# A change to a kernel

A Trainium2 kernel in raw Bass. Each change is traced through the code before it is run; then its result is given, and at the end why.

## The inputs

From the reference program:

~~~python
kernel_name = 'mk_adaln_d2_jaxref_r8_e24b9f'
~~~

The reference program's inputs, by name, type and shape:

~~~text
L0_attn_x: float32 [4, 1024, 128]
L0_attn_W_dq: float32 [32, 128]
L0_attn_W_uq: float32 [128, 32]
L0_attn_W_dkv: float32 [32, 128]
L0_attn_W_uk: float32 [128, 32]
L0_attn_W_uv: float32 [128, 32]
L0_attn_W_o: float32 [128, 128]
L0_ffn_weight: float32 [128, 128]
L0_ffn_bias: float32 [128]
L0_c: float32 [4, 128]
L0_wmod: float32 [128, 768]
L1_attn_wq: float32 [128, 128]
L1_attn_wk: float32 [128, 128]
L1_attn_wv: float32 [128, 128]
L1_attn_wo: float32 [128, 128]
L1_ffn_gamma: float32 [128]
L1_ffn_beta: float32 [128]
L1_ffn_w_q: float32 [2048, 128]
L1_ffn_keys: float32 [8, 32, 2, 128]
L1_ffn_key_in: float32 [1024, 128]
L1_ffn_key_out: float32 [1024, 128]
L1_c: float32 [4, 128]
L1_wmod: float32 [128, 768]
~~~

## The kernel

This version passes the check below. Parts that the changes do not touch are left out, as marked.

~~~python
from contextlib import ExitStack
import numpy as np
import concourse.bass as bass
from concourse import mybir
F32 = mybir.dt.float32
BF16 = mybir.dt.bfloat16
F16 = mybir.dt.float16
U32 = mybir.dt.uint32
ALU = mybir.AluOpType
ACT = mybir.ActivationFunctionType
AX = mybir.AxisListType
P = 128
B, T, C = 4, 1024, 128
TOK = B * T
NT = TOK // P
TB = T // P
CH = 512
NCH = TOK // CH
NH, DH = 16, 8
QH = 4
NG = NH // QH
L = 32
PARTS = 3
KROWS = PARTS * PARTS * DH
KALL = KROWS + PARTS
TWO_ONES = float(np.uint32(0x3F803F80).view(np.float32))
NEG = -1.0e30
EPS = 1e-5
HS, NK, TOPK = 8, 32, 8
NE = NK * NK
EB = NE // P
class Layout:
    pass
def bcast(ap, axis, n):
    v = ap.unsqueeze(axis)
    shape = list(v.shape)
    shape[axis] = n
    return v.broadcast_to(shape)
def setup(nc, ctx, d, k):
    def sb(name, shape, dt=F32):
        return ctx.enter_context(nc.sbuf_tensor(name, shape, dt))
    k.psum = ctx.enter_context(nc.psum_tensor("psum", [P, 8 * CH], F32))
    k.bank = [k.psum[:, i * CH:(i + 1) * CH] for i in range(8)]
    k.X = sb("X", [P, NT, C])
    k.mod_c = sb("mod_c", [P, 2, 6, B])
    k.gate = sb("gate", [P, NCH, C])
    k.bn_w = sb("bn_w", [P, 2])
    k.w_sim = sb("w_sim", [P, 2 * HS * NK])
    k.key_in_t = sb("key_in_t", [P, EB, P])
    k.key_out = sb("key_out", [P, EB, C])
    k.ident = sb("ident", [P, P])
    k.ident16 = sb("ident16", [P, P], BF16)
    k.identh = sb("identh", [P, P], F16)
    k.mask_a = sb("mask_a", [P, P], BF16)
    k.mask_b = sb("mask_b", [P, P], BF16)
    k.stats = sb("stats", [P, NT, 6])
    k.mean = sb("mean", [P, NT])
    k.rstd = sb("rstd", [P, NT])
    k.tmp = sb("tmp", [P, 4, NT])
    k.half = sb("half", [P, NT])
    k.qs = nc.dram_tensor("q_parts", (PARTS, C, TOK), BF16, kind="Internal").ap()
    k.ks = nc.dram_tensor("k_parts", (PARTS, C, TOK), BF16, kind="Internal").ap()
def setup_attention(nc, ctx, k):
    def sb(name, shape, dt=F32):
        return ctx.enter_context(nc.sbuf_tensor(name, shape, dt))
    k.mod_t = sb("mod_t", [P, 2, B, 4, C])
    k.w_q0 = sb("w_q0", [P, C])
    k.w_k0 = sb("w_k0", [P, C])
    k.w_v0 = sb("w_v0", [P, C])
    k.w_q1 = sb("w_q1", [P, 2, C])
    k.w_k1 = sb("w_k1", [P, 2, C])
    k.w_v1 = sb("w_v1", [P, C])
    k.w_o1 = sb("w_o1", [P, C])
    k.w_f0 = sb("w_f0", [P, C])
    k.bias_t = sb("bias_t", [P, C])
    k.Y = sb("Y", [P, NT + TB, C])
    k.V = sb("V", [P, NT, C])
def weights(nc, d, k):
    with ExitStack() as ctx:
        def sb(name, shape, dt=F32):
            return ctx.enter_context(nc.sbuf_tensor(name, shape, dt))
        def sem(name):
            return ctx.enter_context(nc.semaphore(name))
        c8 = sb("c8", [2 * B, C])
        sil = sb("sil", [P, 4, 2 * B])
        sil_b = sb("sil_b", [P, 2 * B, P])
        wmod = sb("wmod", [P, 2, 6 * C])
        wdq = sb("wdq", [L, C])
        wuq = sb("wuq", [P, L])
        wdkv = sb("wdkv", [L, C])
        wuk = sb("wuk", [P, L])
        wuv = sb("wuv", [P, L])
        wo = sb("wo", [P, C])
        w1 = sb("w1", [P, 4, C])
        wq = sb("wq", [P, 2 * HS, C])
        keys = sb("keys", [P, 2, 2, C])
        keys_t = sb("keys_t", [P, 4, P])
        kin = sb("kin", [P, EB, C])
        brow = sb("brow", [1, C])
        ones1 = sb("ones1", [1, P])
        wuq_t = sb("wuq_t", [L, P])
        wo_t = sb("wo_t", [P, P])
        aq_t = sb("aq_t", [P, C])
        keff_t = sb("keff_t", [L, C])
        veff = sb("veff", [L, C])
        gsign = sb("gsign", [P, 2 * B, 2, C])
        gabs = sb("gabs", [P, 2 * B, C])
        loaded = sem("w_loaded")
        small = sem("w_small")
        consts = sem("w_consts")
        turned = sem("w_turned")
        taken = sem("w_taken")
        e_neg = sem("w_exp")
        chain = sem("w_chain")
        pb = k.bank
        with nc.Block() as block:
            @block.sync
            def _(sp):
                sp.dma_start(c8[0:B, :], d["L0_c"]).then_inc(small, 16)
                sp.dma_start(c8[B:2 * B, :], d["L1_c"]).then_inc(small, 16)
                sp.dma_start(wuq[:, :], d["L0_attn_W_uq"]).then_inc(small, 16)
                sp.dma_start(wo[:, :], d["L0_attn_W_o"]).then_inc(small, 16)
                sp.dma_start(brow[:, :], d["L0_ffn_bias"].rearrange("(a c) -> a c", a=1)).then_inc(small, 16)
                sp.dma_start(wdq[:, :], d["L0_attn_W_dq"]).then_inc(small, 16)
                sp.dma_start(wdkv[:, :], d["L0_attn_W_dkv"]).then_inc(small, 16)
                sp.dma_start(wuk[:, :], d["L0_attn_W_uk"]).then_inc(small, 16)
                sp.dma_start(wuv[:, :], d["L0_attn_W_uv"]).then_inc(small, 16)
                for j, name in enumerate(("wq", "wk", "wv", "wo")):
                    sp.dma_start(w1[:, j, :], d[f"L1_attn_{name}"]).then_inc(small, 16)
                for b in range(B):
                    sp.dma_start(k.X[:, b * TB:(b + 1) * TB, :],
                                 d["L0_attn_x"][b].rearrange("(n p) c -> p n c", p=P)).then_inc(loaded, 16)
            @block.scalar
            def _(act):
                for layer in range(2):
                    act.dma_start(wmod[:, layer, :], d[f"L{layer}_wmod"]).then_inc(loaded, 16)
                for side in range(2):
                    for g in range(2):
                        act.dma_start(keys[:, g, side, :],
                                      d["L1_ffn_keys"][4 * g:4 * g + 4, :, side, :]
                                      .rearrange("h k d -> (h k) d")).then_inc(loaded, 16)
                act.dma_start(kin[:, :, :], d["L1_ffn_key_in"].rearrange("(a b) c -> a b c", b=EB)).then_inc(loaded, 16)
                act.dma_start(k.key_out[:, :, :],
                              d["L1_ffn_key_out"].rearrange("(a b) c -> a b c", b=EB)).then_inc(loaded, 16)
                act.dma_start(wq[:, :, :], d["L1_ffn_w_q"].rearrange("(s p) c -> p s c", p=P)).then_inc(loaded, 16)
                act.dma_start(k.w_f0[:, :], d["L0_ffn_weight"]).then_inc(loaded, 16)
                act.dma_start(k.bn_w[:, 0:1], d["L1_ffn_gamma"].rearrange("(c a) -> c a", a=1)).then_inc(loaded, 16)
                act.dma_start(k.bn_w[:, 1:2], d["L1_ffn_beta"].rearrange("(c a) -> c a", a=1)).then_inc(loaded, 16)
                act.wait_ge(turned, 1)
                nc.scalar.activation(sil[:, 0, :], pb[0][:, 0:2 * B], ACT.Exp, scale=-1.0).then_inc(e_neg, 1)
            @block.gpsimd
            def _(pool):
                nc.gpsimd.memset(k.ident[:, :], 0.0).then_inc(consts, 1)
                nc.gpsimd.memset(k.mask_a[:, :], 0.0).then_inc(consts, 1)
                nc.gpsimd.memset(k.mask_b[:, :], 0.0).then_inc(consts, 1)
                nc.gpsimd.memset(k.half[:, :], -0.5)
                nc.gpsimd.memset(ones1[:, :], 1.0).then_inc(consts, 1)
                pool.wait_ge(consts, 4)
                nc.gpsimd.affine_select(out=k.ident[:, :], in_=k.ident[:, :], compare_op=ALU.not_equal, fill=1.0,
                                        base=0, pattern=[[-1, P]], channel_multiplier=1).then_inc(consts, 1)
                nc.gpsimd.affine_select(out=k.mask_a[:, :], in_=k.mask_a[:, :], compare_op=ALU.is_ge, fill=NEG,
                                        base=0, pattern=[[-1, P]], channel_multiplier=1).then_inc(consts, 1)
                nc.gpsimd.affine_select(out=k.mask_b[:, :], in_=k.mask_b[:, :], compare_op=ALU.is_ge, fill=NEG,
                                        base=0, pattern=[[1, P]], channel_multiplier=-1).then_inc(consts, 1)
            @block.tensor
            def _(pe):
                pe.wait_ge(small, 13 * 16)
                pe.wait_ge(consts, 7)
                nc.tensor.transpose(pb[0][:, 0:2 * B], c8[:, :], k.ident[0:2 * B, 0:2 * B]).then_inc(turned, 1)
                nc.tensor.transpose(pb[1][0:L, 0:P], wuq[:, :], k.ident[:, :])
                nc.tensor.transpose(pb[1][:, P:2 * P], wo[:, :], k.ident[:, :])
                nc.tensor.matmul(pb[1][:, 2 * P:3 * P], ones1[:, :], brow[:, :], start=True, stop=True)
                for j in range(4):
                    last = nc.tensor.transpose(pb[2][:, j * P:(j + 1) * P], w1[:, j, :], k.ident[:, :])
                last.then_inc(turned, 1)
                pe.wait_ge(loaded, 16 * 16)
                for g in range(2):
                    for side in range(2):
                        nc.tensor.transpose(pb[3][:, (2 * g + side) * P:(2 * g + side + 1) * P], keys[:, g, side, :],
                                            k.ident[:, :])
                for b in range(EB):
                    last = nc.tensor.transpose(pb[4 + b // 4][:, (b % 4) * P:(b % 4 + 1) * P], kin[:, b, :],
                                               k.ident[:, :])
                last.then_inc(turned, 1)
                pe.wait_ge(taken, 1)
                nc.tensor.matmul(pb[6][:, 0:C], wdq[:, :], wuq_t[:, :], start=True, stop=True)
                nc.tensor.matmul(pb[6][:, C:2 * C], wuq_t[:, :], wdq[:, :], start=True, stop=True)
                nc.tensor.matmul(pb[6][0:L, 2 * C:3 * C], wuv[:, :], wo_t[:, :], start=True, stop=True).then_inc(turned, 1)
                pe.wait_ge(taken, 2)
                nc.tensor.matmul(pb[7][0:L, 0:C], wuk[:, :], aq_t[:, :], start=True, stop=True)
                nc.tensor.matmul(pb[7][:, 2 * C:3 * C], wdkv[:, :], veff[:, :], start=True, stop=True).then_inc(turned, 1)
                pe.wait_ge(taken, 3)
                nc.tensor.matmul(pb[7][:, C:2 * C], wdkv[:, :], keff_t[:, :], start=True, stop=True).then_inc(turned, 1)
                pe.wait_ge(taken, 4)
                for layer in range(2):
                    for j in range(6):
                        at = (6 * layer + j) * B
                        last = nc.tensor.matmul(pb[0][:, at:at + B], wmod[:, layer, j * C:(j + 1) * C],
                                                sil[:, 3, layer * B:(layer + 1) * B], start=True, stop=True)
                last.then_inc(turned, 1)
                pe.wait_ge(taken, 5)
                for s in range(2 * HS):
                    side, h = s // HS, s % HS
                    last = nc.tensor.matmul(pb[7][:, s * NK:(s + 1) * NK], wq[:, s, :],
                                            keys_t[:, 2 * (h // 4) + side, (h % 4) * NK:(h % 4 + 1) * NK],
                                            start=True, stop=True)
                last.then_inc(turned, 1)
                for layer in range(2):
                    for b in range(B):
                        last = nc.tensor.matmul(pb[1 + (layer * B + b) % 4], sil_b[:, layer * B + b, :],
                                                wmod[:, layer, 2 * C:6 * C], start=True, stop=True)
                        last.then_inc(turned, 1)
                        if layer == 0 and b == B - 1:
                            pe.wait_ge(taken, 10)
            @block.vector
            def _(dve):
                count = [0]
                def link(ins):
                    count[0] += 1
                    ins.then_inc(chain, 1)
                    dve.wait_ge(chain, count[0])
                dve.wait_ge(turned, 2)
                nc.vector.tensor_copy(wuq_t[:, :], pb[1][0:L, 0:P])
                nc.vector.tensor_copy(k.bias_t[:, :], pb[1][:, 2 * P:3 * P])
# ... lines 225 to 233 left out
                nc.vector.tensor_copy(k.ident16[:, :], k.ident[:, :])
# ... lines 235 to 268 left out
                for j in (0, 3):
                    sg = gsign[:, :, j // 3, :]
                    nc.vector.tensor_scalar(sg, mt[:, :, j, :], 0.0, 2.0, ALU.is_ge, ALU.mult)
# ... lines 272 to 281 left out
        last = nc.vector.bn_stats(k.stats[:, bass.ds(n, 1), :].rearrange("p a s -> p (a s)"),
                                  k.X[:, bass.ds(n, 1), :].rearrange("p a c -> p (a c)"))
# ... lines 284 to 307 left out
        self.engine, self.sem, self.count = engine, sem, 0
# ... lines 309 to 314 left out
        last = nc.vector.tensor_scalar(out[:, j, :], k.X[:, bass.ds(tile + j, 1), :].rearrange("p a c -> p (a c)"),
                                       k.mean[:, bass.ds(tile + j, 1)], k.rstd[:, bass.ds(tile + j, 1)],
                                       ALU.subtract, ALU.mult)
    return last
def project(nc, d, k, layer):
    with ExitStack() as ctx:
        def sb(name, shape, dt=F32):
            return ctx.enter_context(nc.sbuf_tensor(f"{name}_{layer}", shape, dt))
        def sem(name):
            return ctx.enter_context(nc.semaphore(f"{name}_{layer}"))
# ... lines 325 to 343 left out
        held = sem("p_held")
# ... lines 345 to 349 left out
        with nc.Block() as block:
# ... lines 351 to 415 left out
                        for j in range(CH // P):
                            ins = nc.tensor.matmul(bank_v[:, j * C:(j + 1) * C], ht[u][:, j * P:(j + 1) * P],
                                                   weight_v[:, :], start=True, stop=True)
                        ins.then_inc(proj_done, 1)
                each(pe, NCH // 2, pair)
            @block.scalar
            def _(act):
                def pair(it, first, last):
                    for u in range(2):
                        act.wait_ge(xt_ready, 2 * it + (u + 1))
                        if not first:
                            act.wait_ge(proj_done, 2 * it + (u - 1))
                        act.sem_inc(held, 1)
                        nc.scalar.activation(ht[u][:, :], k.bank[u], ACT.Identity,
                                             bias=k.mod_c[:, layer, 0, bass.ds(it, 1)],
                                             scale=k.mod_c[:, layer, 1, bass.ds(it, 1)]).then_inc(h_ready, 1)
                        act.wait_ge(proj_done, 2 * it + (u + 1))
                        for w in range(2):
                            if rope:
                                act.wait_ge(full_ready, 4 * it + (2 * u + w + 1))
                            if not first:
                                act.wait_ge(stored[u][w], 16 * it)
                            nc.scalar.activation(parts[u][w][:, 0, :], turn[w][:, 2, :] if rope else bank_q[w],
                                                 ACT.Copy).then_inc(hi_ready, 1)
                        nc.scalar.activation(k.V[:, bass.ds((2 * it + u) * (CH // P), CH // P), :],
                                             bank_v.rearrange("p (n c) -> p n c", c=C), ACT.Copy).then_inc(act_free, 1)
                        for w in range(2):
                            act.wait_ge(rest_ready, 4 * it + (2 * u + w + 1))
                            nc.scalar.activation(parts[u][w][:, 1, :], rest[u][w][:, :], ACT.Copy).then_inc(mid_ready, 1)
                each(act, NCH // 2, pair)
            @block.gpsimd
            def _(pool):
                norm_root(nc, pool, k, var_ready, rstd_ready)
                def pair(it, first, last):
                    for u in range(2):
                        for w in range(2):
                            pool.wait_ge(mid_ready, 4 * it + (2 * u + w + 1))
                            nc.gpsimd.tensor_tensor(parts[u][w][:, 2, :], rest[u][w][:, :], parts[u][w][:, 1, :],
                                                    ALU.subtract).then_inc(parts_ready, 1)
                each(pool, NCH // 2, pair)
PIECES = [(h, max(1, CH // w) if w <= CH // 2 else 1, t, k0, w)
          for t in range(TB)
          for k0, w in [(0, min(CH, (t + 1) * P))] + ([(CH, (t + 1) * P - CH)] if (t + 1) * P > CH else [])
          for h in range(0, QH, max(1, CH // w) if w <= CH // 2 else 1)]
HALF = TB // 2
STEPS = [([(0, 0)], 0)] + [([(TB - j, 0), (j, j * P)], 0) for j in range(1, HALF)] + [([(HALF, HALF * P)], HALF * P)]
NS = len(STEPS)
SHARES = [[(key, c0, c1) for key, col in parts
           for c0, c1 in ((col, min(col + T - key * P, CH)), (max(col, CH), col + T - key * P)) if c0 < c1]
          for parts, _ in STEPS]
RING = 2
JOBS = 2 + len(PIECES) + 1
# ... lines 468 to 477 stand in the diff
def ring_job(n):
    return n + (2 if n >= EARLY else 0)
def attention(nc, k, layer):
    with ExitStack() as ctx:
        def sb(name, shape, dt=F32):
            return ctx.enter_context(nc.sbuf_tensor(f"{name}_{layer}", shape, dt))
        def sem(name):
            return ctx.enter_context(nc.semaphore(f"{name}_{layer}"))
        qop = [sb(f"qop{s}", [P, QH, T], BF16) for s in range(NG)]
        kop = [sb(f"kop{s}", [P, QH, T], BF16) for s in range(NG)]
        vop = [sb(f"vop{s}", [P, TB, QH, 32]) for s in range(2)]
        probs = sb("probs", [P, PBUF, T])
        out_sb = sb("out_sb", [P, T])
        neg_max = sb("neg_max", [P, QH, TB])
        neg_two = sb("neg_two", [P, 2, QH, HALF])
        left = sb("left", [P, QH * TB])
        max_parts = sb("max_parts", [P, PARTS, QH * TB], BF16)
        MAXROWS = PARTS * QH * TB
        max_t = sb("max_t", [MAXROWS, P], BF16)
        recip = sb("recip", [P, 2, TB // 2, QH])
        op_clear = sem("a_op_clear")
        v_clear = sem("a_v_clear")
        loaded = [sem(f"a_loaded{s}") for s in range(NG)]
        v_ready = sem("a_v")
        ring_full = sem("a_ring_full")
        ring_read = sem("a_ring_read")
        small = sem("a_small")
        parts_ready = sem("a_max_parts")
        max_in = sem("a_max_in")
        scored = sem("a_scored")
        exped = sem("a_exped")
        summed = sem("a_summed")
        out_ready = sem("a_out")
        rcp = sem("a_rcp")
        held = sem("a_held")
        score = [k.psum[:, 0:T], k.psum[:, T:2 * T]]
        out_ps = [k.bank[4], k.bank[5]]
        ring = [k.bank[6], k.bank[7]]
        LOADS = 16 * 2 * PARTS * PARTS
        QB = NG
        def job0(it, g):
            return (QB * JOBS) * it + (FIRST_JOBS + JOBS * g), (FIRST_JOBS + JOBS * g) % RING
        with nc.Block() as block:
            @block.sync
            def _(sp):
                def load(batch, g):
                    at = bass.ds(batch * T, T)
                    chans = slice(g * QH * DH, (g + 1) * QH * DH)
                    for i in range(PARTS):
                        for j in range(PARTS):
                            r = PARTS * DH * i + DH * j
                            for op, scratch, part in ((qop, k.qs, i), (kop, k.ks, j)):
                                sp.dma_start(op[g][r:r + DH, :, :],
                                             scratch[part, chans, at].rearrange("(h d) t -> d h t", d=DH)
                                             ).then_inc(loaded[g], 16)
                def store_max(done, g):
                    sp.wait_ge(ring_read, done)
                    sp.dma_start(qop[g][KROWS:KALL, :, :].rearrange("a h (n q) -> a (h n) q", q=P),
                                 max_t[:, :]).then_inc(max_in, 16)
                for g in range(NG - 1):
                    sp.wait_ge(op_clear, g + 1)
                    load(0, g)
                sp.wait_ge(op_clear, NG)
                store_max(FIRST_JOBS, 0)
                def batch(it, last):
                    for g in range(NG):
                        if g == 0 or not last:
                            sp.wait_ge(summed, (QB * NS) * it + (NS * g + 2))
                            sp.sem_inc(held, 1)
                            load(it + (g + NG - 1) // NG, (g + NG - 1) % NG)
                        if g < NG - 1 or not last:
                            store_max(job0(it, g)[0] + JOBS, (g + 1) % NG)
                with sp.Fori(0, B - 1) as it:
                    batch(it, False)
                batch(B - 1, True)
            @block.gpsimd
            def _(pool):
                pool.wait_ge(v_clear, 1)
                def stage(tile, g, s):
                    src = k.V[:, bass.ds(tile, TB), g * QH * DH:(g + 1) * QH * DH]
                    nc.gpsimd.tensor_copy(vop[s][:, :, :, 0:DH],
                                          src.rearrange("p n (h c) -> p n h c", c=DH)).then_inc(v_ready, 1)
                stage(0, 0, 0)
                def batch(it, last):
                    for g in range(NG):
                        if g < NG - 1 or not last:
                            pool.wait_ge(summed, (QB * NS) * it + (NS * g + 2))
                            pool.sem_inc(held, 1)
                            stage(TB * (it + (g + 1) // NG), (g + 1) % NG, (g + 1) % 2)
                with pool.Fori(0, B - 1) as it:
                    batch(it, False)
                batch(B - 1, True)
            @block.vector
            def _(dve):
                for s in range(NG):
                    nc.vector.memset(kop[s][P // 2:KALL, :, :].rearrange("p h t -> p (h t)").bitcast(F32),
                                     TWO_ONES).then_inc(op_clear, 1)
                for s in range(2):
                    last = nc.vector.memset(vop[s][:, :, :, :], 0.0)
                last.then_inc(v_clear, 1)
                nc.vector.memset(out_sb[:, :], 1.0).then_inc(rcp, 1)
                dve.wait_ge(v_clear, 1)
                for s in range(2):
                    nc.vector.memset(vop[s][:, :, :, DH:DH + 1], 1.0)
                def maxima(quad, job, bank0, first, between=None):
                    for n, (h, heads, t, k0, w) in enumerate(PIECES):
                        if between and n == EARLY:
                            between()
                        at = ring_job(n) if between else n
                        dst = (neg_max[:, h:h + heads, t] if t < HALF
                               else neg_two[:, k0 // CH, h:h + heads, t - HALF])
                        dve.wait_ge(ring_full, job + (at + 1))
                        nc.vector.tensor_reduce(dst, ring[(bank0 + at) % RING][:, 0:heads * w]
                                                .rearrange("p (h k) -> p h k", h=heads), AX.X, ALU.max,
                                                negate=True).then_inc(ring_read, 1)
                    dve.wait_ge(ring_read, job + (at + 1))
                    flat = neg_max[:, :, :].rearrange("p h n -> p (h n)")
                    nc.vector.tensor_tensor(neg_max[:, :, HALF:TB], neg_two[:, 0, :, :], neg_two[:, 1, :, :],
                                            ALU.min).then_inc(small, 1)
                    dve.wait_ge(small, 4 * quad + 1)
                    nc.vector.tensor_copy(max_parts[:, 0, :], flat).then_inc(small, 1)
                    dve.wait_ge(small, 4 * quad + 2)
                    nc.vector.tensor_tensor(left[:, :], flat, max_parts[:, 0, :], ALU.subtract).then_inc(small, 1)
                    dve.wait_ge(small, 4 * quad + 3)
                    nc.vector.tensor_copy(max_parts[:, 1, :], left[:, :]).then_inc(small, 1)
                    dve.wait_ge(small, 4 * quad + 4)
                    nc.vector.tensor_tensor(max_parts[:, 2, :], left[:, :], max_parts[:, 1, :],
                                            ALU.subtract).then_inc(parts_ready, 1)
                    dve.wait_ge(ring_full, job + (at + 2))
                    if not first:
                        dve.wait_ge(max_in, 16 * quad)
                    nc.vector.tensor_copy(max_t[:, :], ring[(bank0 + at + 1) % RING][0:MAXROWS, 0:P // 2]
                                          .bitcast(BF16)).then_inc(ring_read, 1)
                def divide(job, bank0, tile, g, count):
                    for m in range(2):
                        view = ring[(bank0 + m) % RING].rearrange("p (n h c) -> p n h c", n=TB // 2, h=QH)
                        dve.wait_ge(ring_full, job + (m + 1))
                        nc.vector.reciprocal(recip[:, m, :, :], view[:, :, :, DH]).then_inc(rcp, 1)
                        dve.wait_ge(rcp, count + (m + 2))
                        dst = k.Y[:, bass.ds(tile + m * (TB // 2), TB // 2), g * QH * DH:(g + 1) * QH * DH]
                        nc.vector.tensor_tensor(dst.rearrange("p n (h c) -> p n h c", c=DH), view[:, :, :, 0:DH],
                                                bcast(recip[:, m, :, :], 3, DH), ALU.mult).then_inc(ring_read, 1)
                maxima(0, 0, 0, True)
                def batch(it, last):
                    for g in range(NG):
                        job, bank0 = job0(it, g)
                        def divide_last(early):
                            divide(job + early, bank0 + early, TB * it + (TB if g else 0), (g + NG - 1) % NG,
                                   (2 * QB) * it + 2 * g)
                        if g < NG - 1 or not last:
                            maxima(QB * it + (g + 1), job, bank0, False, lambda: divide_last(EARLY))
# ... lines 629 to 633 left out
                job, bank0 = job0(B - 1, NG - 1)
                divide(job + 2, bank0, TB * B, NG - 1, 2 * QB * B)
            @block.scalar
            def _(act):
                act.sem_inc(exped, 2)
                act.sem_inc(out_ready, 1)
                def exp(it, g, n):
                    j, h = n // QH, n % QH
                    lo = STEPS[j][1]
                    n += QH * NS * g
                    act.wait_ge(scored, (QB * NS * QH) * it + (n + 1))
                    if h == 0:
                        act.wait_ge(summed, (QB * NS) * it + (NS * g + j + 1))
                    nc.scalar.activation(probs[:, n % PBUF, lo:T], score[n % 2][:, lo:T], ACT.Exp,
                                         scale=float(DH) ** -0.5).then_inc(exped, 1)
                for n in range(LEAD):
                    exp(0, 0, n)
                def batch(it, last):
                    for g in range(NG):
                        for n in range(LEAD, NS * QH):
                            exp(it, g, n)
                        if g < NG - 1 or not last:
                            for n in range(LEAD):
                                exp(it, g + 1, n)
                        act.wait_ge(summed, (QB * NS) * it + (NS * (g + 1) + 2))
                        early = EARLY if g < NG - 1 or not last else 0
                        act.wait_ge(ring_full, job0(it, g)[0] + (early + 2))
                        nc.scalar.activation(out_sb[:, :], k.psum[:, 2 * T:3 * T], ACT.Copy).then_inc(out_ready, 1)
                with act.Fori(0, B - 1) as it:
                    batch(it, False)
                batch(B - 1, True)
            @block.tensor
            def _(pe):
                def form(g, piece, job, bank, first):
                    h, heads, t, k0, w = piece
                    if not first:
                        pe.wait_ge(ring_read, job - 1)
                    for i in range(heads):
                        dst = ring[bank][:, i * w:(i + 1) * w]
                        diag = k0 <= t * P < k0 + w
                        last = nc.tensor.matmul(dst, qop[g][0:KROWS, h + i, t * P:(t + 1) * P],
                                                kop[g][0:KROWS, h + i, k0:k0 + w], start=True, stop=not diag)
                        if diag:
                            last = nc.tensor.matmul(dst[:, t * P - k0:(t + 1) * P - k0], k.ident16[:, :],
                                                    k.mask_a[:, :], start=False, stop=True)
                    last.then_inc(ring_full, 1)
                def turn_max(quad, job, bank):
                    pe.wait_ge(parts_ready, quad + 1)
                    pe.wait_ge(ring_read, job - 1)
                    nc.tensor.transpose(ring[bank][0:MAXROWS, 0:P // 2].bitcast(BF16),
                                        max_parts[:, :, :].rearrange("p a m -> p (a m)"),
                                        k.ident16[:, :]).then_inc(ring_full, 1)
                def turn_out(it, g, job, bank, m):
                    pe.wait_ge(out_ready, QB * it + (g + 1))
                    pe.wait_ge(ring_read, job - 1)
                    for n in range(TB // 2):
                        at = (m * (TB // 2) + n) * P
                        last = nc.tensor.transpose(ring[bank][:, n * P:(n + 1) * P], out_sb[:, at:at + P],
                                                   k.ident[:, :])
                    last.then_inc(ring_full, 1)
                def turn_outs(it, g, job, bank0, early):
                    for m in range(2):
                        turn_out(it, g, job + (early + m), (bank0 + early + m) % RING, m)
                def scores(it, g, j, h):
                    n = QH * (NS * g + j) + h
                    pe.wait_ge(exped, (QB * NS * QH) * it + (n + 1))
                    for key, col in STEPS[j][0]:
                        lo = col
                        hi = col + T - key * P
                        for c0, c1 in ((lo, min(hi, CH)), (max(lo, CH), hi)):
                            if c0 >= c1:
                                continue
                            q0 = key * P + c0 - col
                            diag = c0 == lo
                            last = nc.tensor.matmul(score[n % 2][:, c0:c1], kop[g % NG][0:KALL, h, key * P:(key + 1) * P],
                                                    qop[g % NG][0:KALL, h, q0:q0 + c1 - c0], start=True, stop=not diag)
                            if diag:
                                last = nc.tensor.matmul(score[n % 2][:, c0:c0 + P], k.ident16[:, :], k.mask_b[:, :],
                                                        start=False, stop=True)
                    last.then_inc(scored, 1)
                def weigh(it, g, j, part):
                    key, c0, c1 = SHARES[j][part]
                    if part == 0:
                        pe.wait_ge(exped, (QB * NS * QH) * it + (QH * (NS * g + j + 1) + 2))
                        if j == 0:
                            pe.wait_ge(v_ready, QB * it + (g + 1))
                            pe.wait_ge(out_ready, QB * it + (g + 1))
                    q0 = key * P + c0 - dict(STEPS[j][0])[key]
                    half = q0 // CH
                    for h in range(QH):
                        n = QH * (NS * g + j) + h
                        last = nc.tensor.matmul(out_ps[half][32 * h:32 * h + 32, q0 - half * CH:q0 - half * CH + c1 - c0],
                                                vop[g % 2][:, key, h, :], probs[:, n % PBUF, c0:c1],
                                                start=(j == 0), stop=(key == HALF - 1 and half == 0) or key == HALF)
                    if part == len(SHARES[j]) - 1:
                        last.then_inc(summed, 1)
                def form_next(it, g, pieces, between=lambda: None):
                    job, bank0 = job0(it, g)
                    for i, piece in enumerate(pieces):
                        if piece == 0:
                            pe.wait_ge(loaded[(g + 1) % NG], LOADS * it + LOADS * (1 + (g + 1) // NG))
                        if piece == EARLY:
                            turn_outs(it, g, job, bank0, EARLY)
                        at = ring_job(piece)
                        form((g + 1) % NG, PIECES[piece], job + at, (bank0 + at) % RING, False)
                        if i == 0:
                            between()
                    if not len(pieces):
                        between()
                def slot(it, g, n, left):
                    j, h = n // QH, n % QH
                    job, bank0 = job0(it, g)
                    if n == 0:
                        pe.wait_ge(max_in, (16 * QB) * it + 16 * (g + 1))
                    scores(it, g, j, h)
                    def weigh_part():
                        if j and 0 < h <= len(SHARES[j - 1]):
                            weigh(it, g, j - 1, h - 1)
                    form_next(it, g, pieces_at(n) if left else (), weigh_part)
                    if left > 1:
                        form_next(it, g + 1, pieces_at(n - NS * QH))
                    if n == QH - 1 and not left:
                        turn_outs(it, g, job, bank0, 0)
                    if n == TURN_SLOT and left:
                        turn_max(QB * it + g + 1, job + (JOBS - 1), (bank0 + JOBS - 1) % RING)
                pe.sem_inc(summed, 2)
                pe.wait_ge(rcp, 1)
                pe.wait_ge(loaded[0], LOADS)
                for n, piece in enumerate(PIECES):
                    form(0, piece, n, n % RING, n < RING)
                turn_max(0, FIRST_JOBS - 1, (FIRST_JOBS - 1) % RING)
                for n in range(-AHEAD, 0):
                    form_next(0, 0, pieces_at(n))
                for n in range(LEAD):
                    slot(0, 0, n, 2)
                def batch(it, last):
                    for g in range(NG):
                        left = min(2, NG - 1 - g) if last else 2
                        for n in range(LEAD, NS * QH):
                            slot(it, g, n, left)
                        if left:
                            for n in range(LEAD):
                                slot(it, g + 1, n, min(2, NG - 2 - g) if last else 2)
                        for part in range(len(SHARES[NS - 1])):
                            weigh(it, g, NS - 1, part)
# ... lines 779 to 781 left out
                job, bank0 = job0(B - 1, NG - 1)
                for m in range(2):
                    turn_out(B, 0, job + (2 + m), (bank0 + m) % RING, m)
def block_linear(nc, k):
# ... lines 786 to 790 left out
    with ExitStack() as ctx:
        def sb(name, shape, dt=F32):
            return ctx.enter_context(nc.sbuf_tensor(name, shape, dt))
        def sem(name):
            return ctx.enter_context(nc.semaphore(name))
# ... lines 796 to 824 left out
        with nc.Block() as block:
            @block.vector
            def _(dve):
# ... lines 828 to 834 left out
                def quantise(src, dst, n):
                    def blocks(t):
# ... lines 837 to 839 left out
                    link(nc.vector.tensor_reduce(flat(amax), blocks(src), AX.X, ALU.max, apply_absolute_value=True))
# ... lines 841 to 843 left out
                    nc.vector.tensor_tensor(blocks(v), blocks(src), bcast(flat(inv), 2, BLK),
# ... lines 845 to 847 left out
                    nc.vector.tensor_scalar(a, m, 4.0, 2.0, ALU.is_ge, ALU.mult)
                    link(nc.vector.tensor_scalar(s_, m, 2.0, 1.0, ALU.is_ge, ALU.add))
# ... lines 850 to 863 left out
                    nc.vector.tensor_tensor(blocks(dst), blocks(r), bcast(flat(scale), 2, BLK),
# ... lines 865 to 929 left out
        def sb(name, shape, dt=F32):
            return ctx.enter_context(nc.sbuf_tensor(name, shape, dt))
        def sem(name):
            return ctx.enter_context(nc.semaphore(name))
# ... lines 934 to 988 left out
def expert_input(nc, k, h3_t, affine):
    with ExitStack() as ctx:
        def sb(name, shape, dt=F32):
            return ctx.enter_context(nc.sbuf_tensor(name, shape, dt))
        def sem(name):
            return ctx.enter_context(nc.semaphore(name))
# ... lines 995 to 1001 left out
        held = sem("e_held")
        bn_var, bn_root = sem("e_bn_var"), sem("e_bn_root")
        with nc.Block() as block:
            @block.vector
            def _(dve):
# ... lines 1007 to 1010 left out
                def pair(it, first, last):
                    for u in range(2):
# ... lines 1013 to 1016 left out
                        dve.sem_inc(held, 1)
# ... lines 1018 to 1044 left out
            def _(act):
                def pair(it, first, last):
                    for u in range(2):
                        act.wait_ge(xt_ready, 2 * it + (u + 1))
                        act.sem_inc(held, 1)
# ... lines 1050 to 1053 left out
def experts(nc, d, k, h3_t, affine):
# ... lines 1055 to 1065 left out
    with ExitStack() as ctx:
        def sb(name, shape, dt=F32):
            return ctx.enter_context(nc.sbuf_tensor(name, shape, dt))
        def sem(name):
            return ctx.enter_context(nc.semaphore(name))
# ... lines 1071 to 1097 left out
        consts = sem("x_consts")
# ... lines 1099 to 1122 left out
        held = sem("x_held")
# ... lines 1124 to 1133 left out
        with nc.Block() as block:
# ... lines 1135 to 1142 left out
            def _(pool):
                def add(c):
                    pool.wait_ge(yg_ready, c + 1)
                    pool.sem_inc(held, 1)
                    x = k.X[:, bass.ds(c * R, R), :]
                    nc.gpsimd.tensor_tensor(x, x, yg[:, :, :], ALU.add).then_inc(x_ready, 1)
                def gate_experts(c, banks):
                    if banks[0] == 0:
                        pool.wait_ge(gel_in, EB * c + EB)
                    for m in banks:
                        pool.wait_ge(s_in, SB * c + (m + 1))
                        pool.sem_inc(held, 1)
                        at = gel[:, :, :].rearrange("p b (h c) -> p h b c", h=HALVES)[:, :, :, m * SCOL:(m + 1) * SCOL]
                        nc.gpsimd.tensor_tensor(at, at, S[m % 2][:, :, :, :], ALU.mult).then_inc(g_made, 1)
                def add_pairs(c):
                    for n in range(R):
                        pool.wait_ge(top_ready, R * c + (n + 1))
                        pool.sem_inc(held, 1)
# ... lines 1161 to 1163 left out
                def weigh_ids(c):
                    pool.wait_ge(hit_ready, c + 1)
                    pool.sem_inc(held, 1)
                    def ranks(kind):
                        return part_of[:, kind, :, :].rearrange("p i (n t h) -> p (i n) t h", n=R, h=HS)
                    for kind, hit in ((2, 1), (0, 0), (1, 1)):
                        if kind == 1:
                            pool.wait_ge(low_ready, c + 1)
                            pool.sem_inc(held, 1)
# ... lines 1173 to 1188 left out
                nc.gpsimd.memset(wts[0:ROWS, :, 1, :, :], 0.0).then_inc(consts, 1)
                pool.wait_ge(consts, 1)
                nc.gpsimd.memset(wts[ROWS:P, :, 0, :, :], 0.0).then_inc(consts, 1)
                pool.wait_ge(consts, 2)
# ... lines 1193 to 1242 left out
            def _(dve):
                def chained(sem, c, links):
                    done = [0]
                    def link(ins):
# ... lines 1247 to 1249 left out
                        dve.sem_inc(held, 1)
# ... lines 1251 to 1255 left out
                def take(c, first=False):
                    link, done = chained(chain, c, 9)
                    for n in range(R):
                        dve.wait_ge(sim_in, R * c + (n + 1))
                        dve.sem_inc(held, 1)
# ... lines 1261 to 1265 left out
                    dve.sem_inc(held, 1)
# ... lines 1267 to 1273 left out
                    for n in range(R):
                        dve.wait_ge(pairs_ready, R * c + (n + 1))
                        dve.sem_inc(held, 1)
# ... lines 1277 to 1296 left out
                    if not first:
                        dve.wait_ge(turned, c)
                        dve.sem_inc(held, 1)
# ... lines 1300 to 1305 left out
                    dve.sem_inc(held, 1)
# ... lines 1307 to 1315 left out
                    assert done[0] == 9
                def one_hot(c, first):
                    link, done = chained(chain_hot, c, 1)
                    dve.wait_ge(cols_in, 2 * c + 2)
                    dve.sem_inc(held, 1)
# ... lines 1321 to 1325 left out
                    if first:
                        dve.wait_ge(consts, 2)
# ... lines 1328 to 1333 left out
                def gated(c):
# ... lines 1335 to 1337 left out
                    dve.sem_inc(held, 1)
# ... lines 1339 to 1444 left out
~~~

## The check

Each version is built for the chip and then run in the instruction-level simulator with its race detector on. The run must end, and the outputs must be finite and agree with the reference within bounds. A version can fail by a data race, a semaphore race, a deadlock, NaN or inf, wrong values, a read of memory that it has not written, or a refusal by the build. The simulator fills memory that was never written with NaN and refuses most reads of bytes that still belong to an earlier tile. The race detector takes semaphore waits and drains, with what follows from them, as order. Queue order serves between TensorE's matmuls and transposes, except in the row-tile case below; on another engine it does not order a compute instruction's write after an earlier compute instruction's read, whatever the distance. It also counts as data races, when nothing orders them, two engines on one PSUM bank and 32-partition quadrant, reads included; two matmuls from different row tiles of one tiling mode into one bank and quadrant; and two Pool instructions in which different Q7 cores both read or both write the same 16 partitions, the cores being counted from each operand's start partition. A wait on an engine's compute instruction covers its earlier compute instructions. Most reads of SBUF or PSUM bytes last written under another tensor's name are refused, padding included.

## Change 1, to the kernel above

~~~diff
--- before.py
+++ after.py
@@ -468,10 +468,10 @@
 FIRST_JOBS = len(PIECES) + 1
 PBUF = 2 * QH
 EARLY = 15
-FORM_SLOTS = 19
-AHEAD = 4
+FORM_SLOTS = 21
+AHEAD = 5
 LEAD = 2
-TURN_SLOT = 15
+TURN_SLOT = 16
 def pieces_at(slot):
     a, b = (min(len(PIECES), max(0, -(-len(PIECES) * (slot + AHEAD + i) // FORM_SLOTS))) for i in range(2))
     return range(a, b)
~~~

### Trace

1. The diff has one hunk. `FORM_SLOTS` goes 19 to 21, `AHEAD` 4 to 5, and `TURN_SLOT` 15 to 16. These steer `pieces_at`, and so the PE issue order of ring jobs in PSUM banks 6 and 7, with `ring_full`, `ring_read`, `parts_ready` and `max_in`. No buffer or shape changes.

2. The constants: `PIECES` counts 1+2+4+4+5+6+8+8 = 38 for t = 0..7. `JOBS` = 41, `FIRST_JOBS` = 39, `NS` = 5, so a group has 20 slots (0..19). Job numbers in a group, with J = `job0(it, g)[0]`: pieces 0..14 are J..J+14, the two output turns J+15 and J+16, pieces 15..37 J+17..J+39, and the max turn J+40. The next group's piece 0 is J+41.

3. Piece coverage: boundaries are ceil(38(n+5)/21). Slot -5 gives 0..1, slot -4 gives 2..3, slot -1 ends at 10, slot 0 gives piece 10, slot 3 gives 15 and 16, and slot 15 gives piece 37 alone. All 38 are formed once, and the prologue `range(-AHEAD, 0)` forms 0..9, after its own `turn_max`. The prologue is in order.

4. Does the early output turn move? Piece 15 was in slot 3 (pieces 14, 15) and is still in slot 3, after the final `weigh` calls of the preceding group. `out_ready` is reachable there as before. This closes.

5. Do ahead pieces for the following group stay behind the max turn? `if left > 1: form_next(it, g + 1, pieces_at(n - NS * QH))` at n = 15 evaluates `pieces_at(-5)`, which is pieces 0 and 1. The turn is at `n == TURN_SLOT`, slot 16. With the old constants the first ahead slot was 16 and the turn was in 15. Now jobs J+41 and J+42 are issued in slot 15, J+43 and J+44 in slot 16, and J+40 only after those.

6. Does that block? Job J+41 waits `ring_read` >= J+40, reached when vector reduces piece 37. It forms in bank (bank0+1)%2 and lifts `ring_full` to J+41. Vector finishes the max parts and waits `ring_full, job + (at + 2)` with at = 39, that is J+41. Piece 0 meets it, not the transpose. `max_in` >= 16*quad is met by earlier stores. Vector copies and raises `ring_read` to J+41, which releases piece 1. Vector then needs J+42 for piece 0, met by piece 1; piece 2 needs `ring_read` J+42, and piece 3 needs J+43. The max turn has `parts_ready` and `ring_read` >= J+39 already. After it `ring_full` is J+45 and the counts line up again. No cycle forms.

7. Is there a race in bank0? Vector's `max_t` copy reads bank0, last written by job J+38 (piece 36) and covered by the `ring_full` wait. Piece 1 overwrites bank0 only after `ring_read` J+41. Piece 3 overwrites it after piece 1's read. The turn follows piece 3 on the tensor queue, and vector reads piece 3 only after J+45. PSUM writes land in issue order by the Trainium skill's PSUM page. All accesses are ordered, and both semaphores count one producer's increments in queue order, so neither race kind shows here.

8. What does `max_t` hold? It reads `ring[...][0:MAXROWS, 0:P // 2].bitcast(BF16)`, MAXROWS = 96, from piece 36: t = 7, one head, k0 = 512, w = 512. Those are fp32 scores for keys 512..575, outside the diagonal mask. Each fp32 is split in two bf16 entries: the odd one is a rounded-down score, the even one is its low 16 mantissa bits. An arbitrary 16-bit pattern has an all-ones exponent about once in 256, and many others reach magnitudes far past any score. About 6144 low halves are stored.

9. Where does it go? `store_max` waits `ring_read` J+41, already met, and writes the garbage to `qop[g][KROWS:KALL]`. `scores` multiplies these rows by the ones in `kop`, so whole query columns gain inf, NaN or values near 1e30 and above. `ACT.Exp` yields inf or NaN, then the sum and `reciprocal` and multiply give inf times 0 or NaN. This first hits group 1 of batch 0, since group 0 has left = 2.

10. A second fault: the late turn overwrites columns 0..63 of piece 3 before its reduction, so a later row maximum is also off. This one alone would be finite.

11. Weighing: the misread is certain on every schedule, since piece 1 cannot form before vector's copy and the turn stands behind piece 1. No deadlock or race precedes it. The forecast is non-finite values in attention; merely wrong finite values are the alternative if the low halves were tame.

Verdict before the run: it produces NaN or inf (chance of passing: 2 in 100).

### Result

The version produced NaN or inf.

~~~text
NonfiniteError: psum has 22 nan elements, 0.17903645833333331%
~~~

## Trying a fix

Steps 5 to 8 found it: 22 nan are 0.179036% of 12288 = 96 × 128, exactly the bf16 view of psum that the `max_t` copy reads, so it stopped there, before step 9. The repair must put `turn_max` before the following group's pieces.

~~~diff
--- before.py
+++ after.py
@@ -751,10 +751,11 @@
                             weigh(it, g, j - 1, h - 1)
                     form_next(it, g, pieces_at(n) if left else (), weigh_part)
-                    if left > 1:
-                        form_next(it, g + 1, pieces_at(n - NS * QH))
                     if n == QH - 1 and not left:
                         turn_outs(it, g, job, bank0, 0)
                     if n == TURN_SLOT and left:
                         turn_max(QB * it + g + 1, job + (JOBS - 1), (bank0 + JOBS - 1) % RING)
+                    if left > 1 and n >= TURN_SLOT:
+                        ahead = pieces_at(n - NS * QH)
+                        form_next(it, g + 1, range(0 if n == TURN_SLOT else ahead.start, ahead.stop))
                 pe.sem_inc(summed, 2)
                 pe.wait_ge(rcp, 1)
~~~

Slot 16 now issues the max turn as J+40, then pieces 0 to 3 as J+41 to J+44; slot 17 starts at piece 4, so none is lost or repeated. All three constants stay. Piece 37 precedes the turn by a slot, and vector needs no later job to supply `parts_ready`, so no cycle appears. The remaining risk is a count elsewhere that the early NaN stop hid; the ring order is again that of the passing version. Chance of passing: 94 in 100.

The patched version passed the check.

The run confirms that issuing `turn_max` before the ahead pieces cures the fault; the patched version was not run on a chip. No wait or check was touched. It gives up part of `AHEAD = 5`: past the prologue, slot 15 forms no ahead piece, and slot 16 forms pieces 0 to 3 after the turn. Setting `TURN_SLOT` to 15, with the turn still ahead of those pieces, would be another place to mend; untested.

## Why change 1 failed

The deciding rule comes from the code: `ring_full` counts completions without naming jobs, so a wait for a job's count covers that job only if it is among the first that many jobs that the tensor queue issues; for every job's wait to be sound, the queue must issue in number order. Before the change the turn's slot came before the first ahead slot. A chip would be harmed too: the wait passes there as well, and the Trainium skill's PSUM page has PSUM writes land in issue order.

The trace in hindsight. The forecast of the trace was right. Step 6 decided it, with piece 0 meeting the J+41 wait, and step 8 supplied the NaN patterns. The recount agrees: 38 pieces, 41 jobs, 20 slots, J+41 and J+42 in slot 15, J+43 and J+44 in slot 16. The report most likely comes from the `max_t` copy itself, earlier than the scores, `ACT.Exp` and `reciprocal` followed in step 9; that later path was likely not reached. The result settles the doubt in step 11 about tame low halves. The second fault, in step 10, the late turn overwriting piece 3's columns 0 to 63, is absent from the patched version, whose turn is issued before any ahead piece.

To carry over. When a change reorders producers that share one counting semaphore, check for each wait that the job it stands for is among the increments it counts, since the wait counts completions and cannot tell which job arrived. Where every job is waited for by its own number, as here, issue order must equal job-number order, across group boundaries too.
